# A change to a kernel

A Trainium2 kernel in Tile for eight cores. Each change is traced through the code before it is run; then its result is given, and at the end why.

## The inputs

From the reference program:

~~~python
kernel_name = 'mk_vit_tower_cls_d1_tok_img256_r4_b2dc70'
~~~

The reference program's inputs, by name, type and shape, before any split over the cores:

~~~text
x: bfloat16 [128, 3, 224, 224]
cls_tok: bfloat16 [1, 1, 64]
L0_tok_W: bfloat16 [64, 768]
L0_tok_b: bfloat16 [64]
L0_attn_Wq: bfloat16 [64, 64]
L0_attn_Wk: bfloat16 [64, 64]
L0_ffn_gamma: bfloat16 [64]
L0_ffn_beta: bfloat16 [64]
L0_ffn_Wr: bfloat16 [64, 8]
L0_ffn_br: bfloat16 [8]
L0_ffn_W1: bfloat16 [8, 64, 128]
L0_ffn_b1: bfloat16 [8, 128]
L0_ffn_W2: bfloat16 [8, 128, 64]
L0_ffn_b2: bfloat16 [8, 64]
~~~

## The kernel

This version passes the check below. Lines that stand in the diff are not repeated here, as marked.

~~~python
import numpy as np
import ml_dtypes
import concourse.bass as bass
import concourse.tile as tile
from concourse import mybir
from concourse.libnrt import logical_to_physical_core_id, PhysicalAddress
from concourse.replica_groups import get_dma_mask_from_physical
BF = mybir.dt.bfloat16
F32 = mybir.dt.float32
F32R = mybir.dt.float32r
ACT = mybir.ActivationFunctionType
OP = mybir.AluOpType
AX = mybir.AxisListType
NB = 16
N = 197
T = 8 * N
EPS = 1e-5
# ... lines 18 to 24 stand in the diff
    blk[0:64, 0:64] = 1.0 / 64
    blk[64:, 64:] = 1.0 / 64
    c[:, 128:256] = eye - blk
# ... lines 28 to 39 stand in the diff
    with nc.allow_low_precision("bf16 intermediates"):
        _kernel(tc, ins, outs)
def _kernel(tc, ins, outs):
    nc = tc.nc
    x = ins["x"]
    out = outs[0]
    PE, V, S, G, SP = nc.tensor, nc.vector, nc.scalar, nc.gpsimd, nc.sync
    ctab = nc.inline_tensor(_consts(), name="ctab")
    from contextlib import ExitStack
# ... lines 49 to 84 stand in the diff
        bet = cp.tile([64, 1], BF, name="bet")
        Wqk = cp.tile([64, 2, 64], BF, name="Wqk")
        W1r = cp.tile([128, 8, 128], BF, name="W1r")
        W2 = cp.tile([128, 8, 64], BF, name="W2")
        Wrr = cp.tile([128, 8], BF, name="Wrr")
# ... lines 90 to 356 stand in the diff
                    base = lg - r
# ... lines 358 to 385 stand in the diff
~~~

## The check

Each version is built for the chip and then run in the instruction-level simulator with its race detector on. The run must end, and the outputs must be finite and agree with the reference within bounds. A version can fail by a data race, a semaphore race, a deadlock, NaN or inf, wrong values, a read of memory that it has not written, or a refusal by the build. The simulator fills memory that was never written with NaN and refuses most reads of bytes that still belong to an earlier tile. Tile gives a tile its slot at its first write; tiles of one tag take their slots in the order in which the code first writes them, while other ready work may be reordered; a deadlock over slots is found when the kernel is built.

## Change 1, to the kernel above

~~~diff
--- before.py
+++ after.py
@@ -18,7 +18,7 @@
 def input_shard_spec():
     return {"x": (("core_a", "core_b", "hbm"), None, None, None)}
 def _consts():
-    c = np.zeros((128, 720), np.float32)
+    c = np.zeros((128, 780), np.float32)
     eye = np.eye(128, dtype=np.float32)
     c[:, 0:128] = eye
     blk = np.zeros((128, 128), np.float32)
@@ -28,12 +28,12 @@
     c[:, 256:384] = blk
     c[0:64, 384:448] = np.eye(64)
     c[64:, 448:512] = np.eye(64)
-    for g in range(4):
+    for h in range(2):
         for s in range(4):
             for e in range(8):
-                c[g * 32 + s * 8 + e, 512 + g * 4 + s] = 1.0
-                c[e, 528 + g * 32 + s * 8 + e] = 1.0
-    c[:, 656:720] = 1.0
+                c[h * 32 + s * 8 + e, 512 + s] = 1.0
+                c[e, 516 + h * 32 + s * 8 + e] = 1.0
+    c[:, 580:708] = 1.0
     return c.astype(ml_dtypes.bfloat16)
 def kernel(tc, ins, outs):
     nc = tc.nc
@@ -49,36 +49,21 @@
     st = ExitStack()
     with st:
         cp = st.enter_context(tc.sbuf_pool(name="cp", bufs=1))
-        xp = st.enter_context(tc.sbuf_pool(name="xp", bufs=4))
-        wk = st.enter_context(tc.sbuf_pool(name="wk", bufs=2))
-        pe_ = st.enter_context(tc.psum_pool(name="pe", bufs=1))
-        pm = st.enter_context(tc.psum_pool(name="pm", bufs=2))
-        ps = st.enter_context(tc.psum_pool(name="ps", bufs=2))
-        C = cp.tile([128, 720], BF, name="C")
-        Wn = cp.tile([64, 768], BF, name="Wn")
-        SP.dma_start(Wn[:], ins["L0_tok_W"][:, :])
+        sa = ExitStack()
+        xp = sa.enter_context(tc.sbuf_pool(name="xp", bufs=2))
+        wk = sa.enter_context(tc.sbuf_pool(name="wk", bufs=4))
+        pm = sa.enter_context(tc.psum_pool(name="pm", bufs=8))
+        def bank(dt=F32, n=512):
+            return pm.tile([128, n], dt, name="m")
+        Wn = cp.tile([64, 4, 1024], BF, name="Wn")
+        C = cp.tile([128, 780], BF, name="C")
+        V.memset(Wn[:, :, 768:1024], 0.0)
+        SP.dma_start(Wn[:, :, 0:768], ins["L0_tok_W"][:, :].unsqueeze(1).to_broadcast([64, 4, 768]))
         S.dma_start(C[:], ctab[:, :])
         I = C[:, 0:128]
         Cblk = C[:, 128:256]
         Oblk = C[:, 256:384]
         Isel = [C[:, 384:448], C[:, 448:512]]
-        ones = C[:, 656:720]
-        xq = []
-        for q in range(4):
-            xt = []
-            for col in range(2):
-                t = xp.tile([128, 3136], BF, name=f"xq{col}")
-                for g in range(2):
-                    img = 2 * q + g + 8 * col
-                    for c in range(3):
-                        k = (col * 2 + g) * 3 + c
-                        eng = (S if k % 2 else SP) if q == 0 else (G if k in (1, 3, 5, 7, 9) else SP)
-                        eng.dma_start(
-                            t[64 * g + 16 * c:64 * g + 16 * c + 16, :].rearrange("py (ny w) -> py ny w", w=224),
-                            x[img, c].rearrange("(ny py) w -> py ny w", py=16),
-                        )
-                xt.append(t)
-            xq.append(xt)
         bias = cp.tile([128, 1], BF, name="bias")
         cls = cp.tile([128, 1], BF, name="cls")
         gam = cp.tile([128, 1], BF, name="gam")
@@ -90,267 +75,321 @@
         b1r = cp.tile([8, 128], BF, name="b1r")
         b2r = cp.tile([8, 64], BF, name="b2r")
         brr = cp.tile([1, 8], BF, name="brr")
+        G.dma_start(Wqk[:, 0, :], ins["L0_attn_Wq"][:, :])
+        G.dma_start(Wqk[:, 1, :], ins["L0_attn_Wk"][:, :])
         for h in range(2):
             sl = slice(64 * h, 64 * h + 64)
-            S.dma_start(bias[sl, :], ins["L0_tok_b"][:].unsqueeze(1))
-            S.dma_start(cls[sl, :], ins["cls_tok"][0].rearrange("o d -> d o"))
-        S.dma_start(Wqk[:, 0, :], ins["L0_attn_Wq"][:, :])
-        S.dma_start(Wqk[:, 1, :], ins["L0_attn_Wk"][:, :])
+            G.dma_start(bias[sl, :], ins["L0_tok_b"][:].unsqueeze(1))
+            G.dma_start(cls[sl, :], ins["cls_tok"][0].rearrange("o d -> d o"))
+        xo = []
+        n = 0
+        for o in range(2):
+            xt = [xp.tile([128, 14, 2, 14, 16], BF, name=f"x{col}") for col in range(2)]
+            for rp in range(2):
+                for col in range(2):
+                    for r in (2 * rp, 2 * rp + 1):
+                        img = 4 * o + r + 8 * col
+                        for c in range(3):
+                            if o == 0:
+                                eng = S if n % 2 else SP
+                            else:
+                                eng = G if n % 3 == 2 else SP
+                            n += 1
+                            eng.dma_start(
+                                xt[col][32 * r + 8 * c:32 * r + 8 * c + 8].rearrange("p a b c d -> p a (b c d)"),
+                                x[img, c].rearrange("(ny ph pl) w -> ph ny (pl w)", ph=8, pl=2),
+                            )
+            xo.append(xt)
         for h in range(2):
             sl = slice(64 * h, 64 * h + 64)
-            G.dma_start(gam[sl, :], ins["L0_ffn_gamma"][:].unsqueeze(1))
-            G.dma_start(W1r[sl, :, :], ins["L0_ffn_W1"].rearrange("e d h -> d e h"))
+            SP.dma_start(gam[sl, :], ins["L0_ffn_gamma"][:].unsqueeze(1))
+            SP.dma_start(W1r[sl, :, :], ins["L0_ffn_W1"].rearrange("e d h -> d e h"))
             G.dma_start(Wrr[sl, :], ins["L0_ffn_Wr"][:, :])
-        G.dma_start(bet[:], ins["L0_ffn_beta"][:].unsqueeze(1))
-        G.dma_start(W2[:], ins["L0_ffn_W2"].rearrange("e h d -> h e d"))
+        SP.dma_start(bet[:], ins["L0_ffn_beta"][:].unsqueeze(1))
+        SP.dma_start(W2[:], ins["L0_ffn_W2"].rearrange("e h d -> h e d"))
         G.dma_start(b1r[:], ins["L0_ffn_b1"][:, :])
         G.dma_start(b2r[:], ins["L0_ffn_b2"][:, :])
         G.dma_start(brr[:], ins["L0_ffn_br"][:].unsqueeze(0))
         eps1 = cp.tile([128, 1], F32, name="eps1")
         eps2 = cp.tile([128, 1], F32, name="eps2")
-        zero = cp.tile([128, 1], F32, name="zero")
-        G.memset(eps1[:], EPS)
-        G.memset(eps2[:], EPS * EPS)
-        G.memset(zero[:], 0.0)
+        V.memset(eps1[:], EPS)
+        V.memset(eps2[:], EPS * EPS)
+        AT = cp.tile([128, 128], BF, name="AT")
+        V.memset(AT[:], 0.0)
+        WrP = cp.tile([128, 128], F32R, name="WrP")
+        V.memset(WrP[:].bitcast(F32), 0.0)
+        xhrT = cp.tile([128, T + 64], F32R, name="xhrT")
+        V.memset(xhrT[:, T:T + 64].bitcast(F32), 0.0)
+        WT = cp.tile([128, 32, 64], BF, name="WT")
+        Wv = Wn[:].rearrange("e r (cp q) -> e q (r cp)", q=32)
+        for k in range(4):
+            wtp = bank()
+            for i in range(8):
+                PE.matmul(wtp[:, 64 * i:64 * i + 64],
+                          Wv[:, 8 * k + i, :], C[0:64, 0:64],
+                          start=True, stop=True)
+            dst = WT[:, 8 * k:8 * k + 8, :].rearrange("p a b -> p (a b)")
+            if k % 2:
+                S.copy(dst, wtp[:])
+            else:
+                V.tensor_copy(dst, wtp[:])
         biasf = cp.tile([128, 1], F32, name="biasf")
         V.tensor_copy(biasf[:], bias[:])
-        WT = cp.tile([128, 16, 64], BF, name="WT")
-        wtp = pm.tile([128, 16, 64], BF, name="m")
-        Wv = Wn[:].rearrange("e (cp px) -> e px cp", px=16)
-        for g in range(2):
-            for px in range(16):
-                PE.transpose(wtp[64 * g:64 * g + 48, px, :], Wv[:, px], C[0:64, 0:64])
-            V.tensor_copy(WT[64 * g:64 * g + 48], wtp[64 * g:64 * g + 48])
-        AT = cp.tile([128, 128], BF, name="AT")
-        G.memset(AT[:], 0.0)
-        atp = pm.tile([128, 512], F32, name="m")
+        CblkR = cp.tile([128, 128], F32R, name="CblkR")
+        V.tensor_copy(CblkR[:], Cblk)
+        hTs = []
+        for q in range(4):
+            hT = cp.tile([128, 2, N], F32R, name=f"hT{q}")
+            V.tensor_copy(hT[:, :, 0:1], cls[:].unsqueeze(1).to_broadcast([128, 2, 1]))
+            hTs.append(hT)
+        atp = bank()
         for h in range(2):
             sl = slice(64 * h, 64 * h + 64)
             PE.matmul(atp[sl, 0:64], Wqk[:, 1, :], Wqk[:, 0, :], start=True, stop=True)
             V.tensor_scalar(AT[sl, sl], atp[sl, 0:64], 0.125, None, OP.mult)
+        xhT = cp.tile([128, T], BF, name="xhT")
+        h2T = cp.tile([128, T], BF, name="h2T")
+        def patch(o, rs):
+            xt = xo[o]
+            eps = {r: bank() for r in rs}
+            for t in range(32):
+                for col in range(2):
+                    for r in rs:
+                        PE.matmul(
+                            eps[r][64 * col:64 * col + 64, 0:196],
+                            WT[32 * r:32 * r + 24, t, :],
+                            xt[col][32 * r:32 * r + 24, :, t // 16, :, t % 16],
+                            start=(t == 0), stop=(t == 31),
+                            tile_position=(32 * r, 64 * col),
+                        )
+            return eps
+        def layernorm(srcs, eps, scale, dst):
+            cm = bank()
+            for i, s_ in enumerate(srcs):
+                PE.matmul(cm[:, 0:394], CblkR[:], s_, start=(i == 0), stop=(i == len(srcs) - 1))
+            sq = wk.tile([128, 394], BF, name="sq")
+            S.activation(sq[:], cm[:, 0:394], ACT.Square)
+            vm = bank()
+            PE.matmul(vm[:, 0:394], Oblk, sq[:], start=True, stop=True)
+            lv = wk.tile([128, 394], F32, name="lv")
+            S.activation(lv[:], vm[:, 0:394], ACT.Ln, bias=eps[:], scale=scale)
+            rs = wk.tile([128, 394], F32, name="rs")
+            S.activation(rs[:], lv[:], ACT.Exp, scale=-0.5)
+            V.tensor_tensor(dst, cm[:, 0:394], rs[:], OP.mult)
+        def quad(q, ep):
+            hT = hTs[q]
+            hTf = hT[:].rearrange("p a b -> p (a b)")
+            S.activation(hT[:, 0, 1:N], ep[0][:, 0:196], ACT.Identity, bias=biasf[:])
+            V.tensor_scalar(hT[:, 1, 1:N], ep[1][:, 0:196], biasf[:], None, OP.add)
+            xnT = wk.tile([128, 2, N], BF, name="xnT")
+            xnf = xnT[:].rearrange("p a b -> p (a b)")
+            layernorm([hTf], eps1, 1.0, xnf)
+            gp = bank()
+            PE.matmul(gp[:, 0:394], AT[:], xnf, start=True, stop=True)
+            gT = wk.tile([128, 2, N], BF, name="gT")
+            V.tensor_copy(gT[:].rearrange("p a b -> p (a b)"), gp[:, 0:394])
+            tp = bank(BF, 1024)
+            for g in range(2):
+                for b in range(2):
+                    PE.transpose(tp[0:99, 256 * g + 128 * b:256 * g + 128 * b + 128], xnT[:, g, 98 * b:98 * b + 99], I)
+            xn = wk.tile([128, 2, 2, 128], BF, name="xn")
+            V.tensor_copy(xn[0:99].rearrange("p a b c -> p (a b c)"), tp[0:99, 0:512])
+            PT = {}
+            for g in range(2):
+                sps = [bank() for h in range(2)]
+                for b in range(2):
+                    for h in range(2):
+                        sl = slice(64 * h, 64 * h + 64)
+                        PE.matmul(sps[h][0:99, b * N:(b + 1) * N], xnT[sl, g, 98 * b:98 * b + 99], gT[sl, g, :],
+                                  start=True, stop=True)
+                nms = []
+                for h in range(2):
+                    nm = wk.tile([128, 2], BF, name="nm", bufs=16)
+                    V.tensor_reduce(nm[0:99], sps[h][0:99, 0:394].rearrange("p (b n) -> p b n", b=2), AX.X, OP.max,
+                                    negate=True)
+                    nms.append(nm)
+                stp = [bank() for h in range(2)]
+                for b in range(2):
+                    for h in range(2):
+                        sl = slice(64 * h, 64 * h + 64)
+                        PE.matmul(stp[h][0:99, b * N:(b + 1) * N], gT[sl, g, 98 * b:98 * b + 99], xnT[sl, g, :],
+                                  start=(b == 0), stop=False, skip_group_check=True)
+                for h in range(2):
+                    for b in range(2):
+                        PE.matmul(stp[h][0:99, b * N:b * N + 98], nms[h][0:98, 0:1].to_broadcast([98, 99]),
+                                  C[0:98, 0:98], start=False, stop=False, skip_group_check=True)
+                        PE.matmul(stp[h][0:99, b * N + 98:(b + 1) * N], nms[h][0:99, 1:2].to_broadcast([99, 99]),
+                                  C[0:99, 0:99], start=False, stop=True, skip_group_check=True)
+                    pt = wk.tile([128, 2, N], BF, name="pt", bufs=16)
+                    S.activation(pt[0:99].rearrange("p b n -> p (b n)"), stp[h][0:99, 0:394], ACT.Exp)
+                    PT[g, h] = pt
+            av = bank()
+            dn = bank()
+            for g in range(2):
+                for dst, lhs in ((dn, None), (av, xn)):
+                    for b, k in ((0, 98), (1, 99)):
+                        for h in range(2):
+                            sl = slice(64 * h, 64 * h + 64)
+                            PE.matmul(dst[sl, g * N:(g + 1) * N],
+                                      C[0:k, 580:644] if lhs is None else xn[0:k, g, b, sl], PT[g, h][0:k, b, :],
+                                      start=(b == 0), stop=(b == 1), skip_group_check=True)
+            ld = wk.tile([128, 394], F32, name="lv")
+            S.activation(ld[:], dn[:, 0:394], ACT.Ln)
+            rd = wk.tile([128, 394], F32, name="rs")
+            S.activation(rd[:], ld[:], ACT.Exp, scale=-1.0)
+            u = wk.tile([128, 394], F32R, name="u")
+            V.tensor_tensor(u[:], av[:, 0:394], rd[:], OP.mult)
+            cs = slice(394 * q, 394 * q + 394)
+            layernorm([hTf, u[:]], eps2, 1.0 + EPS, xhrT[:, cs])
+            G.tensor_copy(xhT[:, cs], xhrT[:, cs].bitcast(F32))
+            G.tensor_tensor(h2T[:, cs], u[:].bitcast(F32), hTf.bitcast(F32), OP.add)
+        for rp in range(2):
+            e_ = patch(0, (2 * rp, 2 * rp + 1))
+            quad(rp, [e_[2 * rp], e_[2 * rp + 1]])
+        e_ = patch(1, (0, 1, 2, 3))
+        quad(2, [e_[0], e_[1]])
+        quad(3, [e_[2], e_[3]])
         W1g = cp.tile([128, 8, 128], BF, name="W1g")
         gamf = cp.tile([128, 1], F32, name="gamf")
-        G.tensor_copy(gamf[:], gam[:])
-        G.tensor_scalar(W1g[:], W1r[:], gamf[:], None, OP.mult)
-        WrP = cp.tile([128, 128], F32R, name="WrP")
-        G.memset(WrP[:].bitcast(F32), 0.0)
+        V.tensor_copy(gamf[:], gam[:])
+        V.tensor_scalar(W1g[:], W1r[:], gamf[:], None, OP.mult)
         for h in range(2):
             sl = slice(64 * h, 64 * h + 64)
-            G.tensor_scalar(WrP[sl, 8 * h:8 * h + 8], Wrr[sl, :], gamf[sl, :], None, OP.mult)
-        fp = pm.tile([128, 512], F32, name="m")
+            V.tensor_scalar(WrP[sl, 8 * h:8 * h + 8], Wrr[sl, :], gamf[sl, :], None, OP.mult)
+        fp = bank()
         for e in range(8):
             PE.matmul(fp[:, e:e + 1], W1r[0:64, e, :], bet[:], start=(e == 0), stop=False, skip_group_check=True)
         PE.matmul(fp[:, 0:8], b1r[:], C[0:8, 0:8], start=False, stop=True, skip_group_check=True)
         b1p = cp.tile([128, 8], F32, name="b1p")
         V.tensor_copy(b1p[:], fp[:, 0:8])
-        fp2 = pm.tile([128, 512], F32, name="m")
+        fp2 = bank()
         PE.matmul(fp2[:, 0:8], bet[:].to_broadcast([64, 128]), Wrr[0:64, :], start=True, stop=False)
-        PE.matmul(fp2[:, 0:8], C[0:1, 656:657].to_broadcast([1, 128]), brr[:], start=False, stop=True)
+        PE.matmul(fp2[:, 0:8], C[0:1, 580:708], brr[:], start=False, stop=True)
         brb = cp.tile([128, 8], F32, name="brb")
         V.tensor_copy(brb[:], fp2[:, 0:8])
-        fp3 = pm.tile([128, 512], F32, name="m")
-        PE.matmul(fp3[:, 0:64], C[0:8, 528:656], b2r[:], start=True, stop=True)
-        b2rep = cp.tile([128, 64], BF, name="b2rep")
-        V.tensor_copy(b2rep[:], fp3[:, 0:64])
-        Bg = cp.tile([128, 16, 64], BF, name="Bg")
-        G.tensor_tensor(
-            Bg[:], C[:, 512:528].unsqueeze(2).to_broadcast([128, 16, 64]),
-            b2rep[:].unsqueeze(1).to_broadcast([128, 16, 64]), OP.mult,
+        fp3 = bank()
+        PE.matmul(fp3[0:64, 0:64], C[0:8, 516:580], b2r[:], start=True, stop=True)
+        b2rep = cp.tile([64, 64], BF, name="b2rep")
+        V.tensor_copy(b2rep[:], fp3[0:64, 0:64])
+        Bm = cp.tile([64, 4, 64], BF, name="Bm")
+        V.tensor_tensor(
+            Bm[:], C[0:64, 512:516].unsqueeze(2).to_broadcast([64, 4, 64]),
+            b2rep[:].unsqueeze(1).to_broadcast([64, 4, 64]), OP.mult,
         )
-        CblkR = cp.tile([128, 128], F32R, name="CblkR")
-        V.tensor_copy(CblkR[:], Cblk)
-        xhT = cp.tile([128, T], BF, name="xhT")
-        h2T = cp.tile([128, T], BF, name="h2T")
-        LT = cp.tile([16, T], F32, name="LT")
-        If = cp.tile([16, 16], F32, name="If")
-        V.tensor_copy(If[:], C[0:16, 0:16])
-        for q in range(4):
-            ep = pe_.tile([128, 2, 512], F32, name="e")
-            for px in range(16):
-                for g in range(2):
-                    for col in range(2):
-                        PE.matmul(
-                            ep[64 * col:64 * col + 64, g, 0:196],
-                            WT[64 * g:64 * g + 48, px, :],
-                            xq[q][col][64 * g:64 * g + 48, px::16],
-                            start=(px == 0), stop=(px == 15),
-                        )
-            hT = wk.tile([128, 2, N], F32R, name="hT")
-            G.tensor_copy(hT[:, :, 0:1], cls[:].unsqueeze(1).to_broadcast([128, 2, 1]))
-            S.activation(hT[:, :, 1:N], ep[:, :, 0:196], ACT.Identity, bias=biasf[:])
-            hTf = hT[:].rearrange("p a b -> p (a b)")
-            def layernorm(src_flat, eps, scale, dst):
-                cm = pm.tile([128, 512], F32, name="m")
-                PE.matmul(cm[:, 0:394], CblkR[:], src_flat, start=True, stop=True)
-                sq = wk.tile([128, 394], BF, name="sq")
-                S.activation(sq[:], cm[:, 0:394], ACT.Square)
-                vm = pm.tile([128, 512], F32, name="m")
-                PE.matmul(vm[:, 0:394], Oblk, sq[:], start=True, stop=True)
-                lv = wk.tile([128, 394], F32, name="lv")
-                S.activation(lv[:], vm[:, 0:394], ACT.Ln, bias=eps[:], scale=scale)
-                rs = wk.tile([128, 394], F32, name="rs")
-                S.activation(rs[:], lv[:], ACT.Exp, scale=-0.5)
-                V.tensor_tensor(dst, cm[:, 0:394], rs[:], OP.mult)
-            xnT = wk.tile([128, 2, N], BF, name="xnT")
-            xnf = xnT[:].rearrange("p a b -> p (a b)")
-            layernorm(hTf, eps1, 1.0, xnf)
-            tp = pm.tile([128, 2, 2, 128], BF, name="m")
-            for g in range(2):
-                for b in range(2):
-                    PE.transpose(tp[0:99, g, b, :], xnT[:, g, 98 * b:98 * b + 99], I)
-            xn = wk.tile([128, 2, 2, 128], BF, name="xn")
-            V.tensor_copy(xn[0:99], tp[0:99])
-            gp = pm.tile([128, 512], F32, name="m")
-            PE.matmul(gp[:, 0:394], AT[:], xnf, start=True, stop=True)
-            gT = wk.tile([128, 2, N], BF, name="gT")
-            V.tensor_copy(gT[:].rearrange("p a b -> p (a b)"), gp[:, 0:394])
-            PT = []
-            for g in range(2):
-                sp_ = ps.tile([128, 2, 512], F32, name="s")
-                for b in range(2):
-                    for h in range(2):
-                        sl = slice(64 * h, 64 * h + 64)
-                        PE.matmul(sp_[0:99, h, b * N:(b + 1) * N], xnT[sl, g, 98 * b:98 * b + 99], gT[sl, g, :],
-                                  start=True, stop=True)
-                nm = wk.tile([128, 2, 2], BF, name="nm")
-                V.tensor_reduce(
-                    nm[0:99], sp_[0:99, :, 0:394].rearrange("p h (b n) -> p h b n", b=2), AX.X, OP.max, negate=True)
-                stp = ps.tile([128, 2, 512], F32, name="s")
-                for b in range(2):
-                    for h in range(2):
-                        sl = slice(64 * h, 64 * h + 64)
-                        PE.matmul(stp[0:99, h, b * N:(b + 1) * N], gT[sl, g, 98 * b:98 * b + 99], xnT[sl, g, :],
-                                  start=(b == 0), stop=False, skip_group_check=True)
-                for b in range(2):
-                    for h in range(2):
-                        PE.matmul(stp[0:99, h, b * N:b * N + 98], nm[0:98, h, 0:1].to_broadcast([98, 99]), C[0:98, 0:98],
-                                  start=False, stop=False, skip_group_check=True)
-                        PE.matmul(stp[0:99, h, b * N + 98:(b + 1) * N], nm[0:99, h, 1:2].to_broadcast([99, 99]), C[0:99, 0:99],
-                                  start=False, stop=True, skip_group_check=True)
-                pt = wk.tile([128, 2, 2, N], BF, name="pt", bufs=4)
-                S.activation(pt[0:99].rearrange("p h b n -> p h (b n)"), stp[0:99, :, 0:394], ACT.Exp)
-                PT.append(pt)
-            av = pm.tile([128, 512], F32, name="m")
-            dn = pm.tile([128, 512], F32, name="m")
-            for g in range(2):
-                for b, k in ((0, 98), (1, 99)):
-                    for h in range(2):
-                        sl = slice(64 * h, 64 * h + 64)
-                        PE.matmul(av[sl, g * N:(g + 1) * N], xn[0:k, g, b, sl], PT[g][0:k, h, b, :],
-                                  start=(b == 0), stop=(b == 1), skip_group_check=True)
-                for b, k in ((0, 98), (1, 99)):
-                    for h in range(2):
-                        sl = slice(64 * h, 64 * h + 64)
-                        PE.matmul(dn[sl, g * N:(g + 1) * N], C[0:k, 656:720], PT[g][0:k, h, b, :],
-                                  start=(b == 0), stop=(b == 1), skip_group_check=True)
-            ld = wk.tile([128, 394], F32, name="lv")
-            S.activation(ld[:], dn[:, 0:394], ACT.Ln)
-            rd = wk.tile([128, 394], F32, name="rs")
-            S.activation(rd[:], ld[:], ACT.Exp, scale=-1.0)
-            u = wk.tile([128, 394], F32, name="u")
-            V.tensor_tensor(u[:], av[:, 0:394], rd[:], OP.mult)
-            h2 = wk.tile([128, 394], F32R, name="h2")
-            cs = slice(394 * q, 394 * q + 394)
-            G.tensor_tensor(h2[:], u[:], hTf.bitcast(F32), OP.add)
-            xhr = wk.tile([128, 394], F32R, name="xhr")
-            layernorm(h2[:], eps2, 1.0 + EPS, xhr[:])
-            V.tensor_copy(xhT[:, cs], xhr[:].bitcast(F32))
-            G.tensor_copy(h2T[:, cs], h2[:].bitcast(F32))
-            lt = pm.tile([128, 512], F32, name="m")
-            PE.matmul(lt[:, 0:394], WrP[:], xhr[:], start=True, stop=True)
-            S.copy(LT[:, cs], lt[0:16, 0:394])
-        PG = [128, 128, 128, 10]
-        Lsb = cp.tile([128, 2, 4, 4, 8], F32, name="Lsb")
-        G.memset(Lsb[:], 0.0)
-        lp = pm.tile([128, 512], F32, name="m")
-        lpv = lp[:, 0:256].rearrange("p (g s h e) -> p g s h e", g=4, s=4, h=2)
-        for g in range(4):
-            for s in range(4):
-                hi = min(512 * g + 512, T)
-                PE.transpose(lpv[0:PG[g], g, s].rearrange("p h e -> p (h e)"), LT[:, 512 * g + s:hi:4], If[:])
-        for h in range(2):
-            V.tensor_tensor(Lsb[:, h, 0:3], lpv[:, 0:3, :, h], brb[:].unsqueeze(1).unsqueeze(1).to_broadcast([128, 3, 4, 8]), OP.add)
-            V.tensor_tensor(Lsb[0:10, h, 3], lpv[0:10, 3, :, h], brb[0:10].unsqueeze(1).to_broadcast([10, 4, 8]), OP.add)
-        L = Lsb[:].rearrange("p h g s e -> p (h g s) e")
-        m1 = cp.tile([128, 32], F32, name="m1")
-        m2 = cp.tile([128, 32], F32, name="m2")
-        e1 = cp.tile([128, 32, 8], F32, name="e1")
-        e2 = cp.tile([128, 32, 8], F32, name="e2")
-        L2 = cp.tile([128, 32, 8], F32, name="L2")
-        def bc(a):
-            return a.unsqueeze(2).to_broadcast([128, 32, 8])
-        V.tensor_reduce(m1[:], L, AX.X, OP.max)
-        V.tensor_tensor(e1[:], L, bc(m1[:]), OP.is_equal)
-        V.scalar_tensor_tensor(L2[:], e1[:], -1e30, L, OP.mult, OP.add)
-        V.tensor_reduce(m2[:], L2[:], AX.X, OP.max)
-        V.tensor_tensor(e2[:], L2[:], bc(m2[:]), OP.is_equal)
-        dd = cp.tile([128, 32], F32, name="dd")
-        V.tensor_tensor(dd[:], m2[:], m1[:], OP.subtract)
-        ex = cp.tile([128, 32], F32, name="ex")
-        S.activation(ex[:], dd[:], ACT.Exp)
-        dn1 = cp.tile([128, 32], F32, name="dn1")
-        V.tensor_scalar(dn1[:], ex[:], 1.0, None, OP.add)
-        w1 = cp.tile([128, 32], F32, name="w1")
-        V.reciprocal(w1[:], dn1[:])
-        w2 = cp.tile([128, 32], F32, name="w2")
-        V.tensor_tensor(w2[:], ex[:], w1[:], OP.mult)
-        V.tensor_tensor(e1[:], e1[:], bc(w1[:]), OP.mult)
-        V.tensor_tensor(e2[:], e2[:], bc(w2[:]), OP.mult)
-        w = cp.tile([128, 2, 4, 4, 8], F32, name="w")
-        V.tensor_tensor(w[:].rearrange("p h g s e -> p (h g s) e"), e1[:], e2[:], OP.add)
-        wb = cp.tile([128, 256], BF, name="wb")
-        V.tensor_copy(wb[:], w[:].rearrange("p h g s e -> p (h g s e)"))
-        wT = cp.tile([128, 2, 128], BF, name="wT")
-        wtp2 = pm.tile([128, 2, 128], BF, name="m")
-        for h in range(2):
-            PE.transpose(wtp2[:, h, :], wb[:, 128 * h:128 * h + 128], I)
-        V.tensor_copy(wT[:], wtp2[:])
-        hm = cp.tile([128, 8, 2, T], BF, name="hm")
-        outsb = cp.tile([128, 4, 2, 256], BF, name="outsb")
-        recv = cp.tile([128, 4, 8, 2, 256], BF, name="recv")
-        G.memset(recv[:], 0.0)
-        G.memset(outsb[:, 3], 0.0)
-        def up(c):
+        sa.close()
+        sb = st.enter_context(tc.sbuf_pool(name="sb", bufs=1, reuse_waits="tile"))
+        pz = st.enter_context(tc.psum_pool(name="pz", bufs=2, reuse_waits="tile"))
+        py = st.enter_context(tc.psum_pool(name="py", bufs=2, reuse_waits="tile"))
+        pa = st.enter_context(tc.psum_pool(name="pa", bufs=1, reuse_waits="tile"))
+        pr = st.enter_context(tc.psum_pool(name="pr", bufs=1, reuse_waits="tile"))
+        hm = sb.tile([128, 8, 2, T], BF, name="hm")
+        outsb = [cp.tile([128, 2, 256], BF, name=f"os{g}") for g in range(3)]
+        outsb.append(cp.tile([128, 64], BF, name="os3"))
+        recv = [cp.tile([128, 8, 2, 256], BF, name=f"rv{g}") for g in range(3)]
+        recv.append(cp.tile([128, 8, 64], BF, name="rv3"))
+        LO = T - 64
+        def up(lo, hi):
             for e in range(8):
-                z = ps.tile([128, 2, 512], F32, name="s")
+                z = pz.tile([128, 2, 512], F32, name="z")
                 for h in range(2):
                     sl = slice(64 * h, 64 * h + 64)
-                    PE.matmul(z[:, h, 0:394], W1g[sl, e, :], xhT[sl, 394 * c:394 * c + 394], start=True, stop=True)
-                S.activation(hm[:, e, :, 394 * c:394 * c + 394], z[:, :, 0:394], ACT.Gelu, bias=b1p[:, e:e + 1])
-        def down(g):
-            P = PG[g]
-            hi = min(512 * g + 512, T)
-            acc = pe_.tile([128, 2, 512], F32, name="e")
+                    PE.matmul(z[:, h, 0:hi - lo], W1g[sl, e, :], xhT[sl, lo:hi], start=True, stop=True)
+                S.activation(hm[:, e, :, lo:hi], z[:, :, 0:hi - lo], ACT.Gelu, bias=b1p[:, e:e + 1])
+        ws = {}
+        wTs = {}
+        def router(g):
+            nI = 9 if g == 2 else 8
+            lp = pr.tile([128, 6, 16], F32, name="r")
+            for s in range(4):
+                PE.matmul(lp[:, s, :], xhrT[:, 512 * g + s:512 * g + 512:4], WrP[:, 0:16], start=True, stop=True)
+            L = sb.tile([128, 9, 8], F32, name="L", bufs=2)
+            V.tensor_tensor(
+                L[:, 0:8].rearrange("p (h s) e -> p h s e", h=2),
+                lp[:, 0:4, :].rearrange("p s (h e) -> p h s e", h=2),
+                brb[:].unsqueeze(1).unsqueeze(1).to_broadcast([128, 2, 4, 8]), OP.add)
+            if g == 2:
+                for h, c0 in ((0, LO), (1, LO - 64)):
+                    PE.matmul(lp[:, 4 + h, :], xhrT[:, c0:c0 + 128], WrP[:, 0:16], start=True, stop=True)
+                    sl = slice(64 * h, 64 * h + 64)
+                    V.tensor_tensor(L[sl, 8], lp[sl, 4 + h, 8 * h:8 * h + 8], brb[sl, :], OP.add)
+            L = L[:, 0:nI]
+            def tl(nm, shp=(8,)):
+                return sb.tile([128, 9] + list(shp), F32, name=nm, bufs=2)[:, 0:nI]
+            def bc(a):
+                return a.unsqueeze(2).to_broadcast([128, nI, 8])
+            m1, m2, dd, th, w2 = (tl(n_, ()) for n_ in ("m1", "m2", "dd", "th", "w2"))
+            e1, e2, L2, df = (tl(n_) for n_ in ("e1", "e2", "L2", "df"))
+            w = sb.tile([128, 9, 8], F32, name=f"wful{g}")
+            V.tensor_reduce(m1, L, AX.X, OP.max)
+            V.tensor_tensor(e1, L, bc(m1), OP.is_equal)
+            V.scalar_tensor_tensor(L2, e1, -1e30, L, OP.mult, OP.add)
+            V.tensor_reduce(m2, L2, AX.X, OP.max)
+            V.tensor_tensor(e2, L2, bc(m2), OP.is_equal)
+            V.tensor_tensor(dd, m2, m1, OP.subtract)
+            S.activation(th, dd, ACT.Tanh, scale=0.5)
+            V.tensor_scalar(w2, th, 0.5, 0.5, OP.mult, OP.add)
+            V.tensor_tensor(df, e2, e1, OP.subtract)
+            V.tensor_tensor(df, df, bc(w2), OP.mult)
+            V.tensor_tensor(w[:, 0:nI], e1, df, OP.add)
+            wb = sb.tile([128, 72], BF, name="wb", bufs=2)
+            V.tensor_copy(wb[:, 0:8 * nI], w[:, 0:nI].rearrange("p i e -> p (i e)"))
+            tpw = pr.tile([128, 2, 128], BF, name="r")
+            PE.transpose(tpw[0:64, 0, :], wb[:, 0:64], I)
+            wT = sb.tile([64, 128], BF, name=f"wT{g}")
+            V.tensor_copy(wT[:], tpw[0:64, 0, :])
+            ws[g] = w
+            wTs[g] = wT
+            if g == 2:
+                PE.transpose(tpw[0:8, 1, :], wb[:, 64:72], I)
+                wT3 = sb.tile([8, 128], BF, name="wT3")
+                V.tensor_copy(wT3[:], tpw[0:8, 1, :])
+                wTs[3] = wT3
+        accs = {}
+        def down_start(g):
+            acc = pa.tile([128, 2, 256], F32, name="a")
+            accs[g] = acc
             for h in range(2):
-                PE.matmul(acc[0:P, h, 0:256], wT[:, h, 0:P], Bg[:, 4 * g:4 * g + 4, :].rearrange("p s d -> p (s d)"),
-                          start=True, stop=False, skip_group_check=True)
+                PE.matmul(acc[:, h, :], wTs[g][32 * h:32 * h + 32, :],
+                          Bm[32 * h:32 * h + 32].rearrange("p s d -> p (s d)"),
+                          start=(h == 0), stop=False, skip_group_check=True)
                 for s in range(4):
-                    PE.matmul(acc[0:P, h, 64 * s:64 * s + 64], h2T[:, 512 * g + s:hi:4], Isel[h],
+                    PE.matmul(acc[:, h, 64 * s:64 * s + 64], h2T[:, 512 * g + s:512 * g + 512:4], Isel[h],
                               start=False, stop=False, skip_group_check=True)
-                for ep in range(4):
-                    Y = pm.tile([128, 2, 4, 64], F32, name="m")
-                    for ei in range(2):
-                        for s in range(4):
-                            PE.matmul(Y[0:P, ei, s, :], hm[:, 2 * ep + ei, h, 512 * g + s:hi:4], W2[:, 2 * ep + ei, :],
-                                      start=True, stop=True, skip_group_check=True)
-                    wy = wk.tile([128, 2, 4, 64], BF, name="wy", bufs=4)
-                    wv = w[0:P, h, g, :, 2 * ep:2 * ep + 2].rearrange("p s e -> p e s")
-                    V.tensor_tensor(wy[0:P], Y[0:P], wv.unsqueeze(3).to_broadcast([P, 2, 4, 64]), OP.mult)
-                    for ei in range(2):
-                        PE.matmul(acc[0:P, h, 0:256], C[0:P, 0:P], wy[0:P, ei].rearrange("p s d -> p (s d)"),
-                                  start=False, stop=(ep == 3 and ei == 1), skip_group_check=True)
-            V.tensor_copy(outsb[0:P, g], acc[0:P, :, 0:256])
-        ov = out.rearrange("(r h b) n d -> r h (b n) d", r=8, h=2)
-        def oview(r, h, g):
-            lo = 512 * g
-            hi = min(lo + 512, T)
-            return ov[r, h, lo:hi, :].rearrange("(p s) d -> p (s d)", s=4)
-        counts = {}
-        for node in range(2):
-            pass
-        with tc.collective(replica_groups=[list(range(8))], shared_outs=[recv[:]], sems=4) as cc:
+        def down_piece(g, ep):
+            acc = accs[g]
+            for h in range(2):
+                Y = py.tile([128, 2, 4, 64], F32, name="y")
+                for ei in range(2):
+                    for s in range(4):
+                        PE.matmul(Y[:, ei, s, :], hm[:, 2 * ep + ei, h, 512 * g + s:512 * g + 512:4],
+                                  W2[:, 2 * ep + ei, :], start=True, stop=True, skip_group_check=True)
+                wy = sb.tile([128, 2, 4, 64], BF, name="wy", bufs=4)
+                wv = ws[g][:, 4 * h:4 * h + 4, 2 * ep:2 * ep + 2].rearrange("p s e -> p e s")
+                V.tensor_tensor(wy[:], Y[:], wv.unsqueeze(3).to_broadcast([128, 2, 4, 64]), OP.mult)
+                for ei in range(2):
+                    PE.matmul(acc[:, h, :], I, wy[:, ei].rearrange("p s d -> p (s d)"),
+                              start=False, stop=(ep == 3 and ei == 1), skip_group_check=True)
+        def down_end(g):
+            V.tensor_copy(outsb[g][:], accs[g][:])
+        def down3():
+            acc = pa.tile([128, 2, 256], F32, name="a")
+            Y = py.tile([128, 8, 64], F32, name="y")
+            PE.matmul(acc[:, 0, 0:64], wTs[3][:], b2r[:], start=True, stop=False, skip_group_check=True)
+            for h in range(2):
+                sl = slice(64 * h, 64 * h + 64)
+                PE.matmul(acc[sl, 0, 0:64], h2T[:, LO:T], Isel[h], start=False, stop=False, skip_group_check=True)
+                for e in range(8):
+                    PE.matmul(Y[sl, e, :], hm[:, e, h, LO:T], W2[:, e, :], start=True, stop=True,
+                              skip_group_check=True)
+            wy = sb.tile([128, 8, 64], BF, name="wy", bufs=4)
+            V.tensor_tensor(wy[:], Y[:], ws[2][:, 8, :].unsqueeze(2).to_broadcast([128, 8, 64]), OP.mult)
+            for e in range(8):
+                PE.matmul(acc[:, 0, 0:64], I, wy[:, e, :], start=False, stop=(e == 7), skip_group_check=True)
+            V.tensor_copy(outsb[3][:], acc[:, 0, 0:64])
+        ov = out.rearrange("(rh b) n d -> rh (b n) d", rh=16)
+        with tc.collective(replica_groups=[list(range(8))], shared_outs=[r_[:] for r_ in recv], sems=4) as cc:
+            state = {"first": True}
             def send(g):
-                P = PG[g]
                 for arm in tc.SwitchCoreId([mybir.EngineType.Pool, mybir.EngineType.SP], n=256):
                     lg = arm.logical
                     r = lg % 8
@@ -358,28 +397,50 @@
                     ph = [logical_to_physical_core_id(base + k, arm.node_id_4) for k in range(8)]
                     if r != 0:
                         mask = get_dma_mask_from_physical(int(arm) % 128, ph[0])
-                        pa = PhysicalAddress.from_phys(ph[0], node_id=arm.node_id_4)
-                        cc.remote_dma(recv[0:P, g, r], outsb[0:P, g], remote_sem=cc.sems[g],
-                                      pid=pa.pnc, routing_id=pa.rid, dma_engine_mask=mask)
+                        pa_ = PhysicalAddress.from_phys(ph[0], node_id=arm.node_id_4)
+                        cc.remote_dma(recv[g][:, r], outsb[g][:], remote_sem=cc.sems[g],
+                                      pid=pa_.pnc, routing_id=pa_.rid, dma_engine_mask=mask)
                     else:
                         inc = sum(bin(get_dma_mask_from_physical(ph[k], ph[0])).count("1") for k in range(1, 8))
-                        if g == 0:
-                            cc.wait_entry_barrier(synchronizes=[recv[:]])
-                        cc.wait_inc(cc.sems[g], inc, acquire=[recv[:]])
-                        for h in range(2):
-                            SP.dma_start(oview(0, h, g), outsb[0:P, g, h])
-                        for k in range(1, 8):
+                        if state["first"]:
+                            cc.wait_entry_barrier(synchronizes=[r_[:] for r_ in recv])
+                        if g < 3:
+                            def dst(lo, hi):
+                                return ov[lo:hi, 512 * g:512 * g + 512, :].rearrange("rh (p s) d -> p rh (s d)", s=4)
+                            SP.dma_start(dst(0, 2), outsb[g][:])
+                            cc.wait_inc(cc.sems[g], inc, acquire=[recv[g][:]])
+                            SP.dma_start(dst(2, 16), recv[g][:, 1:8].rearrange("p r h f -> p (r h) f"))
+                        else:
+                            ovh = out.rearrange("(r h b) n d -> h r (b n) d", h=2, r=8)
                             for h in range(2):
-                                SP.dma_start(oview(k, h, g), recv[0:P, g, k, h])
-            up(0)
-            up(1)
-            down(0)
-            up(2)
-            down(1)
+                                sl = slice(64 * h + 24, 64 * h + 64)
+                                SP.dma_start(ovh[h, 0, 1536:T, :], outsb[g][sl, :])
+                            cc.wait_inc(cc.sems[g], inc, acquire=[recv[g][:]])
+                            for h in range(2):
+                                sl = slice(64 * h + 24, 64 * h + 64)
+                                SP.dma_start(ovh[h, 1:8, 1536:T, :].rearrange("r t d -> t r d"), recv[g][sl, 1:8])
+                state["first"] = False
+            up(0, 512)
+            router(0)
+            up(512, 1024)
+            router(1)
+            down_start(0)
+            for ep in range(4):
+                down_piece(0, ep)
+            down_end(0)
             send(0)
-            up(3)
+            up(1536, T)
+            up(1024, 1536)
+            router(2)
+            down_start(1)
+            for ep in range(4):
+                down_piece(1, ep)
+            down_end(1)
+            down3()
             send(1)
-            down(2)
+            send(3)
+            down_start(2)
+            for ep in range(4):
+                down_piece(2, ep)
+            down_end(2)
             send(2)
-            down(3)
-            send(3)
~~~

### Trace

1. Hunks in order.
- `_consts`: C goes from 720 to 780 columns. The selector is at 512:516, the replicator at 516:580, ones at 580:708.
- Pools: `xp`, `wk` and `pm` move into ExitStack `sa`. `pm` has bufs=8 under one tag "m". `Wn` becomes [64,4,1024].
- Loads: x goes to `xt[col]` [128,14,2,14,16], in 24-row groups at 32r.
- Setup: WT is built by matmul; `xhrT` gains 64 pad columns; there are four `hT` tiles.
- Phase A: `patch`, `layernorm` with two sources, `quad` with one-bank tiles.
- Phase B after `sa.close()`: pools sb, pz, py, pa, pr; `router(g)`, `down_start`, `down_piece`, `down_end`, `down3`.
- `recv` and `outsb` become lists; the `recv` and `outsb` memsets go; send order is 0, 1, 3, 2.

2. Constants. Row h*32+s*8+e has a one at 512+s, and row e has a one at 516+h*32+s*8+e, at most 579. Ones fill 580:708. The readers use `C[0:k, 580:644]`, `C[0:1, 580:708]`, `C[0:8, 516:580]` and `C[0:64, 512:516]`. All agree with the new table.

3. Weights. A weight column is c*256+py*16+px with py=2ph+pl. The split `(cp q)` with q=32 gives cp=8c+ph and q=16pl+px. The merge `(r cp)` has strides 1024 and 32, and 32*32=1024, so it is one dimension of 128. cp 24..31 fall in columns 768:1024, zeroed by `V.memset(Wn[:, :, 768:1024], 0.0)`. No NaN enters `wtp`.

4. Pixels. Row 32r+8c+ph holds (ny, pl, nx, px), since `(pl w)` is 448 contiguous values. For t=17 the weight is pl=1, px=1 and the moving operand is `[:, :, 1, :, 1]`, 14x14=196. Are unloaded rows 24..31 of each group read? Both operands stop at `32 * r + 24`, so no. Image 4o+r+8col: quad 2 gets o=1, r=0,1, that is images 4 and 5, equal to 2q+g.

5. PE row tiles in `patch`. The Trainium skill's PSUM page warns that different row tiles must not write one bank and quadrant together. Each r has its own `bank()`. The two col tiles of an r share a bank but write partitions 0:64 and 64:128. `start=(t == 0)` with M=64 clears only its own two quadrants. Tile (96,64) is 32-aligned. The remaining question is the rank of rhs (3-D) against a 2-D output of 196; element counts match and no printed line refuses it.

6. Phase A slots. Eight 2 KiB tiles are eight banks. `patch(1, (0, 1, 2, 3))` holds four, two of them until quad 3. Can quad 2 starve? The readers of e_[2] and e_[3] write `hTs[3]`, a cp tile already available, so they are ready work and need no later bank. Elsewhere cm needs only vm after it, av needs only dn, and sps is freed by the reduce. No cycle.

7. Accumulation flags. In `stp[h]` the b=0 matmul of 99 rows clears all four quadrants, and b=1 finds clear bits and overwrites. `nms` adds to both. In av/dn the g=1 start clears the bits of the finished g=0 columns, not their data. These hold.

8. Layernorm 2. Cblk*(hT)+Cblk*(u) equals Cblk*(hT+u). `u` is now F32R, written as such by V. `h2T` is formed by G from SBUF operands only, so no GpSimd PSUM access appears.

9. PSUM in phase B: pz 2x2 banks, py 2x1, pa 1, pr 1, total 8. `sa.close()` frees the eight of `pm`. SBUF: cp about 70 KiB; phase A adds 50,176 bytes for xp and about 45 KiB for wk; phase B adds about 50,432 for hm plus small tiles. That is far below 208 KiB. The overlap of hm with xp is ordered by the pools with `reuse_waits="tile"`, whose body is not printed.

10. Router. Groups 0..2 read columns 512g+s step 4, at most 1535. For g=2 the tails are `xhrT[:, 1512:1640]` and `[:, 1448:1576]`. Is 1576:1640 written? `V.memset(xhrT[:, T:T + 64].bitcast(F32), 0.0)` writes it, to exactly T+64=1640. h=0 keeps partitions 0:64 (tokens 1512..1575), and h=1 keeps 64:128, the same tokens. Both take head columns 8h. The starts inside `lp` clear bits only; its data stay. L[:, 8] is written only for g=2, and `nI` hides it otherwise.

11. Gate. The old weights are 1/(1+exp(dd)) and exp(dd)/(1+exp(dd)). The new w2 = 0.5*tanh(dd/2)+0.5 is the second, and e1+(e2-e1)*w2 gives both. Same values.

12. `down_start`. wT row h*32+s*8+e meets `Bm` row of the same index, K=32 at rows 0 and 32. Both write one bank: a row-tile clash? Between h=0 and h=1 stand four K=128 matmuls of `h2T`, which use every row group, and MATMULs start and complete in program order. The two narrow tiles are not neighbours. `start=(h == 0)` clears the whole bank before h=1's columns are overwritten, so the h=0 partial sum is not disturbed.

13. `down3`. The K=8 matmul with `b2r` starts all 128 partitions, then h2T adds per half with M=64. `hm[:, e, h, 1512:1576]` is covered by up(1024,1536) and up(1536,T), both issued earlier. `ws[2][:, 8, :]` and `wTs[3]` come from router(2). acc in pa (bufs=1) follows `down_end(1)`. The wy shape differs but is 1024 bytes in both uses.

14. Output. Groups 0..2 cover tokens 0..1535; the tail rows 64h+24..64h+63 are tokens 1536..1575. rh=2r+h matches `p r h f -> p (r h) f` for r=1..7, that is rh 2..15. Each output element is written once. `outsb[3]` is fully written by a 128-partition copy, so dropping its memset leaves nothing unwritten.

15. Collective. `recv` loses its memset; who writes what is read? Only `[:, 1:8]` is read, after `cc.wait_inc(cc.sems[g], inc, acquire=[recv[g][:]])`, and slots 1..7 are filled by seven senders over all 128 partitions. Slot 0 is never read. The entry barrier remains in the first send for every r==0 arm, because `state["first"]` changes only after the arm loop. Each g has its own semaphore, so order 0, 1, 3, 2 is harmless. `recv` lives in cp, never shared with closed pools, so an early remote write cannot hit x data. Whether a tile with no local write is placed by `shared_outs` is builder behaviour not printed.

16. Weighing. No certain fault was found. The riskiest new access is the remote write into `recv` without a memset; the per-g wait orders the reads of `recv` behind it. Residual doubt is a build refusal (the 3-D moving operand, slot placement of recv) or a race on pool reuse. The forecast is a pass.

Verdict before the run: it passes the check (chance of passing: 75 in 100).

### Result

The version failed with a data race.

~~~text
concourse.bass_interp.WorkerRaceCondition: Worker process crashed during simulation: 1 (exit code 1), 2 (exit code 1), 3 (exit code 1), 4 (exit code 1), 5 (exit code 1), 6 (exit code 1), 7 (exit code 1), 8 (exit code 1)
Worker 1 raised bass_rust.PsumBankConflict: PSUM bank conflict (core 0): PE WRITE(a_1448) and the earlier PE WRITE(a_1448) both use PSUM bank 6, partitions 0-31, and nothing orders them: the earlier instruction is PE instruction #1652 and engine PE is only synchronized with PE instructions through #1630. PSUM collision: two Tensor Engine matmuls from different row tiles (stationary operands at SBUF partitions 0 and 32, tiling mode 32x128) write the same PSUM bank quadrant (partitions 0-127 and 0-127) without ordering. The PE array runs different row tiles of one tiling mode concurrently; on tr [cut]
Prior Instruction I-1449 :  PE Matmult out=[dt.float32@a_1448_set:[[512, 128], [1, 256]]] in=[dt.bfloat16@Bm_1284_set:[[256, 32], [1, 256]], dt.bfloat16@wT0_1380_set:[[128, 32], [1, 128]]] start_tensor_calc=True stop_tensor_calc=False tile_size=(32, 128) tile_position=(0, 0) ldweights=False  layer=timed_kernel
Current Instruction I-1454 :  PE Matmult out=[dt.float32@a_1448_set+256:[[512, 128], [1, 256]]] in=[dt.bfloat16@Bm_1284_set+8192:[[256, 32], [1, 256]], dt.bfloat16@wT0_1380_set+4096:[[128, 32], [1, 128]]] start_tensor_calc=False stop_tensor_calc=False tile_size=(32, 128) tile_position=(32, 0) ldweights=False  layer=timed_kernel
Prior Instruction Traceback:
File "kernel.py", line 41, in kernel
_kernel(tc, ins, outs)
File "kernel.py", line 427, in _kernel
down_start(0)
File "kernel.py", line 352, in down_start
PE.matmul(acc[:, h, :], wTs[g][32 * h:32 * h + 32, :],
~~~

## Trying a fix

The message names two PE writes of `a_1448` in bank 6: I-1449, K=32 at tile position (0, 0), and I-1454, K=32 at (32, 0). They are the h=0 and h=1 products of `wTs[g][32 * h:32 * h + 32, :]` with `Bm` in `down_start`; the text is cut after "on tr". Both write all 128 partitions of one bank. Step 12 raised the clash but trusted the four K=128 matmuls between; PE is synchronized only through #1630, so for the check these order nothing. The change's 32-row split of `Bm` set it off. A repair can give both products one row tile: K=64 from partition 0, with zeros against the other half's rows. Separate banks would not fit, as PSUM is full. At other printed places different row tiles of one tiling mode have separate banks: `patch`, `sps`, `stp`, `up`.

~~~diff
--- before.py
+++ after.py
@@ -272,9 +272,12 @@
         b2rep = cp.tile([64, 64], BF, name="b2rep")
         V.tensor_copy(b2rep[:], fp3[0:64, 0:64])
-        Bm = cp.tile([64, 4, 64], BF, name="Bm")
-        V.tensor_tensor(
-            Bm[:], C[0:64, 512:516].unsqueeze(2).to_broadcast([64, 4, 64]),
-            b2rep[:].unsqueeze(1).to_broadcast([64, 4, 64]), OP.mult,
-        )
+        Bm = cp.tile([64, 2, 4, 64], BF, name="Bm")
+        V.memset(Bm[:], 0.0)
+        for h in range(2):
+            sl = slice(32 * h, 32 * h + 32)
+            V.tensor_tensor(
+                Bm[sl, h], C[sl, 512:516].unsqueeze(2).to_broadcast([32, 4, 64]),
+                b2rep[sl, :].unsqueeze(1).to_broadcast([32, 4, 64]), OP.mult,
+            )
         sa.close()
         sb = st.enter_context(tc.sbuf_pool(name="sb", bufs=1, reuse_waits="tile"))
@@ -350,6 +353,6 @@
             accs[g] = acc
             for h in range(2):
-                PE.matmul(acc[:, h, :], wTs[g][32 * h:32 * h + 32, :],
-                          Bm[32 * h:32 * h + 32].rearrange("p s d -> p (s d)"),
+                PE.matmul(acc[:, h, :], wTs[g][:],
+                          Bm[:, h].rearrange("p s d -> p (s d)"),
                           start=(h == 0), stop=False, skip_group_check=True)
                 for s in range(4):
~~~

Both bias products now use row tile 0 with K=64, so queue order suffices for them. Rows 32:64 of `Bm[:, 0]` and rows 0:32 of `Bm[:, 1]` are zero, and `wT` is written in full, so each sum keeps its value. `start=(h == 0)` still clears the bank once. `Bm` grows by 512 bytes per partition. The risk left is a later fault in `down3` or the sends that this one hid; a pass is likely. Chance of passing: 83 in 100.

The patched version passed the check.

The pass confirms that two products in one row tile need no order beyond the queue's, and the check found no second fault in `down3` or the sends; it was not run on a chip. This cures the fault: the pair on different row tiles is gone, and the sums stay the same. It gives up only the 32-row operands, for K=64 with half of `Bm` zero. The two edits were tested only together.

## Why change 1 failed

The Trainium skill's PSUM page gives the rule: different row tiles may not access one bank at the same time, and software must synchronize them. Queue order between two TensorE instructions does not supply that.

Before the change, the bias matmul took `wT[:, h, 0:P]` with all 128 rows, and `acc` was [128, 2, 512] F32, so each h also had its own bank.

On a chip, the skill page measures error 1004 when such writes coincide at four or more columns. Whether the intervening matmuls keep this pair from overlapping there is not run.

The trace in hindsight. Step 12 found the exact place and asked "a row-tile clash?", then closed it with "The two narrow tiles are not neighbours", resting on "MATMULs start and complete in program order". Completion order does not forbid overlap: the Trainium skill's TensorE page has different row tiles running concurrently. That the four matmuls between them drain the first tile was assumed. The step is right that these four have K=128 and use every row group, but the check does not take them as ordering.

Step 16, "No certain fault was found", inherits the error. The printed slices `32 * h:32 * h + 32` together with `acc[:, h, :]` of a one-bank tile were enough to show the clash.

Step 5's closing for `patch` remains sound: there each r has its own `bank()`. The patched version keeps step 12's `start=(h == 0)`, and that part of the step holds.

To carry over. When a change slices the contraction rows of a matmul so that operands start at different 32-partition offsets, check that each row tile of one tiling mode writes its own PSUM bank or quadrant, or that a synchronization beyond queue order separates the writes. Full-array matmuls issued in between are not ordering for the checker, and program order on the queue is not enough across row tiles of one tiling mode that write the same PSUM bank quadrant.
